# A change to a kernel

A Trainium2 kernel in raw Bass. Each change is traced through the code before it is run; then its result is given, and at the end why.

## The inputs

From the reference program:

~~~python
kernel_name = 'mk_vit_tower_cls_d2_tok_img768_r4_fc6875'
~~~

The reference program's inputs, by name, type and shape:

~~~text
x: float32 [8, 1, 256, 256]
cls_tok: float32 [1, 1, 192]
L0_tok_w: float32 [192, 1024]
L0_tok_b: float32 [192]
L0_attn_Wq: float32 [192, 192]
L0_attn_Wk: float32 [192, 192]
L0_attn_Wv: float32 [192, 192]
L0_attn_Wo: float32 [192, 192]
L0_ffn_w_fc: float32 [192, 6144]
L0_ffn_w_proj: float32 [6144, 192]
L0_ffn_w_gate: float32 [192, 8]
L1_attn_w_qkv: float32 [576, 192]
L1_attn_b_qkv: float32 [576]
L1_attn_w_proj: float32 [192, 192]
L1_attn_b_proj: float32 [192]
L1_ffn_router_w: float32 [16, 192]
L1_ffn_w1: float32 [192, 3072]
L1_ffn_w2: float32 [3072, 192]
~~~

## The kernel

This version passes the check below. Parts that the changes do not touch are left out, as marked.

~~~python
from contextlib import ExitStack
import concourse.bass as bass
from concourse import mybir
F32 = mybir.dt.float32
BF16 = mybir.dt.bfloat16
F32R = mybir.dt.float32r
I32 = mybir.dt.int32
ALU = mybir.AluOpType
ACT = mybir.ActivationFunctionType
X = mybir.AxisListType.X
XY = mybir.AxisListType.XY
B, D, PATCH = 8, 192, 64
S = PATCH + 1
KC, DC = 2, 96
DM = 2 * (D - 128)
NT = 5
HALF = 4 * S
NH, HD, HC = 12, 16, 6
TOKK = 8
EPS = 1e-5
HT = 128
# ... lines 22 to 29 left out
SLOT = 32
def build(nc, t):
    with ExitStack() as ctx:
        def sb(name, shape, dt=F32):
            return ctx.enter_context(nc.sbuf_tensor(name, shape, dt))
        def sem(name):
            return ctx.enter_context(nc.semaphore(name))
        PB = [ctx.enter_context(nc.psum_tensor(f"bank{i}", [128, 512], F32)) for i in range(8)]
        class Area:
            def __init__(self, name, words):
                self.raw, self.at, self.words = sb(name, [128, words]), 0, words
            def take(self, p, shape):
                n = 1
                for d in shape:
                    n *= d
                assert self.at + n <= self.words
                flat = self.raw[0:p, self.at:self.at + n]
                self.at += n
                names = "abcd"[:len(shape)]
                return flat.rearrange(f"p ({' '.join(names)}) -> p {' '.join(names)}", **dict(zip(names[1:], shape[1:])))
# ... lines 50 to 52 left out
        embed_in = embed_area.take(128, [TOKK, B * PATCH + D])
        patches, w_tok = embed_in[:, :, 0:B * PATCH], embed_in[:, :, B * PATCH:]
        tok_bias = sb("tok_bias", [128, D])
        score_area = Area("score_area", ROWS * S)
        attn1_area = Area("attn1_area", 3 * KC * B * S + B * D + 2 * B * S + 8 * D)
        hidden_area = Area("hidden_area", ROWS * S)
        w_l0 = score_area.take(DC, [4, KC, D])
        w_gate0 = sb("w_gate0", [128, KC, E0])
        w_gate1 = sb("w_gate1", [128, KC, E1])
        ident = sb("ident", [128, 128])
        ident_bf = sb("ident_bf", [128, 128], BF16)
        head_mask = sb("head_mask", [DC, HC])
        cls_mask = sb("cls_mask", [DC, KC, SLOT])
        h = sb("h", [128, NT, D])
        xn = sb("xn", [128, NT, 128 + DM])
        xt = sb("xt", [128, KC, B * S])
        bn6 = sb("bn6", [128, NT, 6])
        mv = sb("mv", [128, NT, 2])
        var_eps = sb("var_eps", [128, NT])
        std = sb("std", [128, NT])
        rstd = sb("rstd", [128, NT])
# ... lines 74 to 81 stand in the diff
        first_root = sb("first_root", [128, 1])
        rsum = sb("rsum", [128, NT])
        rinv = sb("rinv", [128, NT])
        left = sb("left", [128, NT, E1])
        comb0 = sb("comb0", [128, NT, E0])
        comb1 = sb("comb1", [128, NT, E1])
        raw_area = Area("raw_area", 2 * (KC * T0 * HT + T0 * D))
        fc_raw = raw_area.take(128, [2, KC, T0 * HT])
        pj_raw = raw_area.take(128, [2, T0, D])
        fc_hi = sb("fc_hi", [128, 2, KC, T0 * HT], F32R)
        fc_lo = sb("fc_lo", [128, 2, KC, T0 * HT], F32R)
        pj_parts = sb("pj_parts", [128, 2, T0, 2 * D], F32R)
        pj_head = [pj_parts[:, :, :, 0:128], pj_parts[:, :, :, 2 * D - 128:2 * D]]
        pj_tail = [pj_parts[:, :, :, 128:D], pj_parts[:, :, :, D:2 * D - 128]]
        pj_tails = pj_parts[:, :, :, 128:2 * D - 128]
        xt_hi = sb("xt_hi", [128, KC, B * S], F32R)
        xt_lo = sb("xt_lo", [128, KC, B * S], F32R)
# ... lines 99 to 105 stand in the diff
        xn_words = xn[:].rearrange("p i d -> p (i d)")
        tok_w = [tok_w_b[:, 0], tok_w_b[:, 1], xn_words[:, 0:B * S], xn_words[:, B * S:2 * B * S]]
        comb_t = sb("comb_t", [128, B * S])
        row_pick = sb("row_pick", [128, E0 + E1])
        zeros = sb("zeros", [128, HALF], BF16)
        comb_dram = [nc.dram_tensor(f"comb{y}_dram", (n, B * S), F32).ap() for y, n in enumerate((E0, E1))]
        fold = sb("fold", [128, DM // 2])
        wq_raw = attn1_area.take(DC, [8, D])
        wq_amax = sb("wq_amax", [DC, 8])
        wq_scale = sb("wq_scale", [DC, 8])
        wq_inv = sb("wq_inv", [DC, 8])
        wq_int = score_area.take(DC, [8, D])
        w_qkv_t = sb("w_qkv_t", [DC, KC, 6 * DC], F32R)
        w_proj_t = sb("w_proj_t", [DC, KC, D], BF16)
        b_qkv = sb("b_qkv", [DC, 6])
        b_proj = sb("b_proj", [128, D])
        proj_scale = sb("proj_scale", [128, D])
        attn1_area.again()
        qkv = attn1_area.take(DC, [6, B, S])
        qkv_int = sb("qkv_int", [DC, 6, B, S], BF16)
        k_heads = attn1_area.take(DC, [6, B * S]).rearrange("p a b -> p (a b)").bitcast(BF16).rearrange(
# ... lines 127 to 129 left out
        for area in (embed_area, raw_area, score_area, attn1_area, hidden_area):
            area.again()
        v_pairs = embed_area.take(128, [4, NH, 2, HD + 1])
        neg_n = embed_area.take(128, [ROWS, S // 2 + 1]).rearrange("p r s -> p (r s)").bitcast(BF16)[:, 0:ROWS * S].rearrange(
            "p (r s) -> p r s", s=S)
        pow2 = raw_area.take(128, [ROWS, S])
        v1_flat = raw_area.take(S, [B, D])
        o1 = embed_area.take(128, [4, NH, HD])
        sc = score_area.take(128, [ROWS, S])
        quot = hidden_area.take(128, [ROWS, S // 2 + 1]).rearrange("p r s -> p (r s)").bitcast(BF16)[:, 0:ROWS * S].rearrange(
            "p (r s) -> p r s", s=S)
        e_t = attn1_area.take(128, [4 * HC, 128])
        e_cls = attn1_area.take(S, [2, 128])
        v_raw = attn1_area.take(LR, [B, HC, HD])
        v_last = attn1_area.take(LR, [4, NH, 2, HD + 1])
        e_last = hidden_area.take(LR, [4, 128])
# ... lines 146 to 166 left out
        def col(name, n=1):
            if name not in columns:
                columns[name] = (sum(w for _, w in columns.values()), n)
                assert sum(w for _, w in columns.values()) <= 80
            at, w = columns[name]
            return c[:, at:at + w]
        def colp(name, p, i=0):
            at, _ = columns[name]
# ... lines 175 to 183 left out
        w_l0_in = sem("w_l0_in")
# ... lines 185 to 187 left out
        bq_in = sem("bq_in")
        raw_in = [sem(f"raw_in{s}") for s in range(2)]
        w_hi_done = [sem(f"w_hi_done{s}") for s in range(2)]
        w_lo_done = [sem(f"w_lo_done{s}") for s in range(2)]
        dve_done = sem("dve_done")
        act_done = sem("act_done")
        tok_mm = sem("tok_mm")
        ident_ready = sem("ident_ready")
        mv_ready = sem("mv_ready")
        eps_ready = sem("eps_ready")
        std_ready = sem("std_ready")
        rstd_ready = sem("rstd_ready")
        shift_ready = sem("shift_ready")
        xn_act = sem("xn_act")
        xn_dve = sem("xn_dve")
# ... lines 203 to 219 stand in the diff
        gate_turn = sem("gate_turn")
        soft_in = sem("soft_in")
        soft_exp = sem("soft_exp")
        comb_ready = sem("comb_ready")
        comb_mm = sem("comb_mm")
        comb_t_ready = sem("comb_t_ready")
        xhi_ready = sem("xhi_ready")
        xlo_ready = sem("xlo_ready")
        comb_t_zero = sem("comb_t_zero")
        zeros_ready = sem("zeros_ready")
        comb_out = sem("comb_out")
        tok_w_in = [sem(f"tok_w_in{k}") for k in range(4)]
        entry_mm = [sem(f"entry_mm{n}") for n in range(2)]
        entry_out = [sem(f"entry_out{n}") for n in range(2)]
        weighted = [sem(f"weighted{n}") for n in range(2)]
# ... lines 235 to 292 left out
        def tile_tokens(fm, kc, i):
            return fm[:, kc, i * 128:i * 128 + rows(i)]
        def pairs(cols):
            return cols.rearrange("p (i q) -> p i q", q=2 * S)
        def cls_cols(cols):
            return pairs(cols)[:, :, 0:2 * S:2 * S - 1]
        def patch_at(b):
            return 1 if b % 2 == 0 else 0
        def half(fm, kc, n):
            return fm[:, kc, 4 * n:4 * n + 4, :]
        def xt_half(kc, n):
            return xt[0:DC, kc, n * HALF:(n + 1) * HALF]
        def chunk_rows(r):
            return 128 if r % 2 else DC
        def xt_patches(r, j, i):
            if r % 2 == 0:
                return pairs(xt[0:DC, j, :])[:, i:i + 2, 1:129]
            return xt[:, j, i * 128:(i + 2) * 128].rearrange("p (i q) -> p i q", i=2)
        def rows(i):
            return 128 if i < 4 else B
        CHUNKS = [(0, 14), (14, 26), (26, 38), (38, 50)]
        TURN_BANKS = [(1, 2), (3, 0), (1, 2), (3, 0)]
# ... lines 315 to 320 left out
        class Tile:
            def __init__(self, y, expert, turn, first, load, j):
                self.expert, self.turn, self.first, self.load, self.j = expert, turn, first, load, j
# ... lines 324 to 332 left out
        for tiles in TILES:
            order = [("h", 0), ("h", 1), ("w", 0)]
            for x in range(2, len(tiles)):
                order += [("w", tiles[x].turn)] * (tiles[x].first and tiles[x].made) + [("h", x)]
            ENTRIES.append(order)
        def entries_of(y, x):
            order = ENTRIES[y]
            at = order.index(("h", x))
            return order[at - 1:at + 1] if TILES[y][x].first and TILES[y][x].made else order[at:at + 1]
        def first_tile(y, turn):
            return next(x for x, tile in enumerate(TILES[y]) if tile.turn == turn)
        def weights_from_dram(y, turn):
            earlier = [(0, n) for n in range(MADE[0], E0)] + [(1, n) for n in range(MADE[1], E1)]
            return sum(n % 4 == turn % 4 for _, n in earlier[:earlier.index((y, turn)) + 1])
# ... lines 347 to 351 left out
        def _(sp):
            for k in range(TOKK):
                sp.dma_start(embed_in[:, k, :], t["embed_in"][k]).then_inc(tok_in[k], 16)
            sp.dma_start(w_l0[:], t["w_l0"]).then_inc(w_l0_in, 16)
# ... lines 356 to 393 left out
            for b in range(B):
                lo = (b % 2) * PATCH
                if b % 4 == 0:
                    sp.wait_ge(h_done, 4 + b // 4)
                sp.dma_start(t["out"][b, 1:S, :], h[lo:lo + PATCH, b // 2, :]).then_inc(out_done, 16)
# ... lines 399 to 402 left out
        def _(pool):
# ... lines 404 to 428 left out
            own = last_mask[:].unsqueeze(2)
            pool.wait_ge(consts_in, 80)
            for i in range(4):
                for b in range(2):
                    for q in range(2):
                        pool.tensor_tensor(v_last[:, i, q::2, b, 0:HD], v_raw[:, 2 * i + b], own[:, q::2].broadcast_to([LR, HC, HD]),
                                           ALU.mult).then_inc(v_last_ready, 1)
                pool.tensor_scalar(v_last[:, i, :, :, HD], own.broadcast_to([LR, NH, 2]), 1.0, 0.0, ALU.mult,
# ... lines 437 to 440 left out
            for n, (a, z) in enumerate(CHUNKS[:-1]):
# ... lines 442 to 445 left out
        def _(pe):
# ... lines 447 to 449 left out
            def transpose_x(r):
                for i in range(NT):
                    done, of = (xn_act, 2) if i % 2 else (xn_dve, 3)
                    pe.wait_ge(done, of * (r + r // 2) + (i // 2 + 1) * (1 + r % 2))
                    n = rows(i)
# ... lines 455 to 460 left out
            def fill(n, bank=7):
                for _ in range(n):
                    pe.matmul(PB[bank][:, 0:HALF], zeros[:, 0:128], zeros[:], start=True, stop=True, skip_group_check=True)
# ... lines 464 to 466 left out
            def mm_kc(out, lhs, rhs):
                for kc in range(KC):
                    last = pe.matmul(out, lhs(kc), rhs(kc), start=(kc == 0), stop=(kc == KC - 1))
                return last
            def gate(r, w, n):
                wait_xt(r)
                pe.wait_ge(gates_in, 48)
                for m in range(2):
                    mm_kc(PB[3 + m][0:n, 0:HALF], lambda kc: w[0:(128, DM // 2)[kc], kc, 0:n],
                          lambda kc: xt[0:(128, DM // 2)[kc], kc, m * HALF:(m + 1) * HALF]).then_inc(gate_mm, 1)
                fill(6)
                pe.wait_ge(gate_out, 2 * (r // 2 + 1))
                for i in range(NT):
                    last = pe.transpose(PB[5][0:rows(i), i * n:(i + 1) * n], logits_t[0:n, i * 128:i * 128 + rows(i)],
                                        ident[0:n, 0:n])
                last.then_inc(gate_turn, 1)
            def split3(out, lhs, rhs, start, stop):
                for n, (a, b) in enumerate(((0, 0), (0, 1), (1, 0))):
                    mm = pe.matmul(out, lhs[a], rhs[b], start=start and n == 0, stop=stop and n == 2,
                                   skip_group_check=True)
                return mm
            def comb_turn(layer, n_exp):
                pe.wait_ge(comb_ready, layer + 1)
                for i in range(NT):
                    n = rows(i)
# ... lines 492 to 503 left out
            def ffn(y, n_exp):
                tiles = TILES[y]
                def entry(kind, x):
# ... lines 507 to 509 left out
                    for n in range(2):
                        if k >= 2:
                            pe.wait_ge(entry_out[y], 2 * k - 3 + n)
                        out, tok = PB[PAIRS[k % 2][n]][:, 0:HALF], slice(n * HALF, (n + 1) * HALF)
# ... lines 514 to 526 left out
                def project(x):
# ... lines 528 to 530 left out
                    for n in range(2):
                        pe.wait_ge(hid_lo_ready[y], 2 * x + n + 1)
                        tok = slice(n * HALF, (n + 1) * HALF)
                        split3(PB[SUMS[n]][:, 0:HALF], (pj_head[0][:, s, j], pj_head[1][:, s, j]),
                               (hid_hi[:, x % 3, tok], hid_lo[:, x % 3, tok]), x == 0, True)
                        for part, hidden in enumerate((hid_hi, hid_lo)):
                            mm = pe.matmul(PB[SUMS[2 + n]][:, 0:HALF], pj_tails[:, s, j],
# ... lines 538 to 550 left out
            def turn_back(layer):
                for i in range(NT):
# ... lines 553 to 555 left out
                    out, at = PB[(0, 1, 6)[i // 2]][0:rows(i)], (i % 2) * D
                    pe.transpose(out[:, at:at + 128], tile_tokens(xt, 0, i), ident[:])
                    last = pe.matmul(out[:, at + 128:at + D], tile_tokens(xt, 1, i), fold[:], start=True, stop=True)
                    if i % 2 or i == 4:
                        last.then_inc(back_mm, 1)
            def statistics(r, stat, n, p):
                pe.wait_ge(stat_ready, r + 1)
                pe.transpose(PB[6][0:n, 0:p], stat, ident[0:p, 0:p]).then_inc(stat_t, 1)
                pe.wait_ge(red_ready, r + 1)
                pe.matmul(PB[7][:, 0:n], red[0:n, r:r + 1].broadcast_to([n, 128]), ident[0:n, 0:n],
                          start=True, stop=True).then_inc(stat_b, 1)
            for k in range(TOKK):
                pe.wait_ge(tok_in[k], 16)
                for i in range(4):
                    mm = pe.matmul(PB[i][:, 0:D], patches[:, k, i * 128:(i + 1) * 128], w_tok[:, k, :],
                                   start=(k == 0), stop=(k == TOKK - 1))
# ... lines 572 to 620 stand in the diff
            transpose_x(1)
            fill(4)
            gate(1, w_gate0, E0)
            wait_split_x(1)
            ffn(0, E0)
            turn_back(0)
            fill(34)
            transpose_x(2)
            fill(16)
            wait_split_x(2)
            for j in range(6):
                for n in range(2):
                    g = 2 * j + n
                    if g >= 8:
                        pe.wait_ge(qkv_ready, g - 7)
                    for kc in range(KC):
                        for part, x in enumerate((xt_hi, xt_lo)):
                            mm = pe.matmul(PB[g % 8][0:DC, 0:HALF], w_qkv_t[:, kc, j * DC:(j + 1) * DC],
                                           x[0:DC, kc, n * HALF:(n + 1) * HALF], start=kc + part == 0, stop=kc + part == 2)
                    mm.then_inc(qkv_mm, 1)
            statistics(0, stat_q[:].rearrange("p a j -> p (a j)"), 12, DC)
            def turn_v():
                own = [ident_bf[0:DC, 0:DC].rearrange("p (h q d) -> p h q d", q=2, d=HD)[:, :, q] for q in range(2)]
                pe.wait_ge(v_int_ready, 1)
                pe.wait_ge(ident_ready, 1)
                for n in range(2):
                    for what in range(3):
                        bank = PB[2 * what + n]
                        for b in range(4 * n, 4 * n + 4):
                            for kc in range(KC):
                                v = qkv_int[:, 4 + kc, b, :]
                                if what == 0:
                                    at = (b % 4) * D + kc * DC
                                    last = pe.transpose(bank[:, :].bitcast(BF16)[0:S, at:at + DC], v, ident_bf[0:DC, 0:DC])
                                else:
# ... lines 656 to 658 left out
                                    pe.matmul(bank[0:m, at:at + DC // 2], even, own[0], start=True, stop=True)
                                    last = pe.matmul(bank[m:z, at:at + DC // 2], odd, own[1], start=True, stop=True)
                        last.then_inc(v1_mm, 1)
            pe.wait_ge(q_cls_ready, 1)
            for b in range(B):
                lo = SLOT * (b % 4)
                last = mm_kc(PB[1][lo:lo + SLOT, (b // 4) * S:(b // 4 + 1) * S], lambda kc: q_cls[:, kc, b, :],
# ... lines 666 to 669 left out
            for i in range(4):
                for kc in range(KC):
# ... lines 672 to 674 left out
                    bank = PB[2 + g % 6]
                    for b in (2 * i, 2 * i + 1):
                        lo = (b % 2) * PATCH
                        last = pe.matmul(bank[lo:lo + PATCH, 0:HC * S], qkv_int[:, kc, b, patch_at(b):patch_at(b) + PATCH],
# ... lines 679 to 683 left out
            def turn_rows(c):
# ... lines 685 to 694 left out
                for g, bank in enumerate(TURN_BANKS[c]):
                    for k in ((0, 1, 2, 3), (4, 5))[g]:
                        at = (k % 4) * 128
                        last = pe.transpose(PB[bank][:, at:at + 128], flat[:, 2 * S * k + 1:2 * S * k + 129], ident[:])
                    if g:
                        for parity in range(2):
                            last = pe.matmul(PB[bank][32 * parity:32 * parity + HC, 256:384],
# ... lines 702 to 743 left out
            for i in range(NT):
                last = mm_kc(PB[3 + i // 2][0:rows(i), (i % 2) * D:(i % 2 + 1) * D],
                             lambda kc: tile_tokens(o1_t, kc, i), lambda kc: w_proj_t[:, kc, :])
                if i % 2 or i == 4:
                    last.then_inc(y1_mm, 1)
            statistics(3, stat_y[:], 4, 128)
            fill(50, 1)
            transpose_x(3)
            fill(4)
            gate(3, w_gate1, E1)
            wait_split_x(3)
            ffn(1, E1)
            turn_back(1)
        @block.scalar
        def _(act):
            def layernorm(r):
                if r == 0:
# ... lines 761 to 766 stand in the diff
                                   bias=shift[:, i:i + 1]).then_inc(xn_act, 1)
                    if r % 2:
                        act.activation(xn[:, i, D:], h[:, i, 128:D], ACT.Identity, scale=rstd[:, i:i + 1],
                                       bias=shift[:, i:i + 1]).then_inc(xn_act, 1)
                act.wait_ge(xt_mm, NT * r + 2)
                p = chunk_rows(r)
                for j in range(KC):
                    src = PB[0][0:p, :].rearrange("p (i j q) -> p i j q", i=2, j=2)[:, :, j]
                    act.activation(xt_patches(r, j, 0), src, ACT.Copy).then_inc(xt_act, 1)
                act.wait_ge(xt_mm, NT * r + 5)
                for j in range(KC):
                    to = (xt[:, j, 512:520].rearrange("p (i b) -> p i b", b=2) if r % 2
                          else cls_cols(xt[0:DC, j, :]))
                    act.activation(to, PB[2][0:p, j * B:(j + 1) * B].rearrange("p (i b) -> p i b", b=2),
                                   ACT.Copy).then_inc(xt_act, 1)
                if r:
                    act.wait_ge(xt_act, 4 * (r + 1))
                    act.wait_ge(xt_dve, 2 * (r + 1))
                    act.activation(xt_hi[0:p, 0, :], xt[0:p, 0, :], ACT.Copy).then_inc(xhi_ready, 1)
                    if r % 2:
                        k = DM // 2
                        act.activation(xt_hi[k:DM, 1, :], xt[k:DM, 1, :], ACT.Copy).then_inc(xhi_ready, 1)
                        act.activation(x_mix[0:k, :], xt[0:k, 1, :], ACT.Copy).then_inc(xhi_ready, 1)
                    else:
                        act.activation(xt_hi[0:p, 1, :], xt[0:p, 1, :], ACT.Copy).then_inc(xhi_ready, 1)
# ... lines 792 to 794 left out
            def turned_weights():
                for kc in range(KC):
                    act.wait_ge(wint_t_mm, kc + 1)
                    act.activation(w_qkv_t[:, kc, 0:4 * DC], PB[2 + kc][0:DC, 0:4 * DC], ACT.Copy).then_inc(wint_t_ready, 1)
                for kc in range(KC):
                    act.wait_ge(wint_t_mm, kc + 3)
                    act.activation(w_qkv_t[:, kc, 4 * DC:6 * DC], PB[4 + kc][0:DC, 0:2 * DC], ACT.Copy).then_inc(act_done, 1)
                    act.activation(w_proj_t[:, kc, :], PB[4 + kc][0:DC, 2 * DC:4 * DC], ACT.Copy).then_inc(wint_t_ready, 1)
                    act.activation(proj_scale[:, kc * DC:(kc + 1) * DC], PB[4 + kc][:, 4 * DC:5 * DC],
                                   ACT.Copy).then_inc(wint_t_ready, 1)
            def weights_hi(load, piece):
                s, w = load % 2, LOAD_TILES[load]
                act.wait_ge(raw_in[s], 32 * (load // 2 + 1))
                if piece < 2:
                    ins = act.activation(fc_hi[:, s, piece, 0:w * HT], fc_raw[:, s, piece, 0:w * HT], ACT.Copy)
                else:
                    ins = act.activation(pj_parts[:, s, 0:w, 0:D], pj_raw[:, s, 0:w, :], ACT.Copy)
                ins.then_inc(w_hi_done[s], 1)
            def ffn(y):
                tiles = TILES[y]
                def entry(kind, x):
                    k = ENTRIES[y].index((kind, x))
                    for n in range(2):
                        act.wait_ge(entry_mm[y], 2 * k + n + 1)
                        src, tok = PB[PAIRS[k % 2][n]][:, 0:HALF], slice(n * HALF, (n + 1) * HALF)
# ... lines 820 to 823 left out
                def hi_part(x):
                    for n in range(2):
                        act.wait_ge(weighted[y], 2 * x + n + 1)
                        tok = slice(n * HALF, (n + 1) * HALF)
                        act.activation(hid_hi[:, x % 3, tok], hid_w[:, x % 2, tok], ACT.Copy).then_inc(hid_hi_ready[y], 1)
# ... lines 829 to 841 left out
                            entry(*e)
                    hi_part(x)
                    next_weights(x)
            def comb_turned(layer, n_exp):
                if layer == 0:
                    act.wait_ge(comb_t_zero, 1)
                act.wait_ge(comb_mm, layer + 1)
                act.activation(comb_t[0:n_exp, 0:512], PB[2][0:n_exp, :], ACT.Copy).then_inc(comb_t_ready, 1)
                act.activation(comb_t[0:n_exp, 512:520], PB[3][0:n_exp, 0:B], ACT.Copy).then_inc(comb_t_ready, 1)
            def sums_out(layer):
                act.wait_ge(pj_mm[layer], len(TILES[layer]))
                for c in range(KC):
                    act.activation(xt[:, c, 0:HALF], PB[SUMS[2 * c]][:, 0:HALF], ACT.Copy).then_inc(sum_act, 1)
            act.wait_ge(eps_ready, 1)
            act.activation(first_root[:], eps_c[:], ACT.Sqrt)
# ... lines 857 to 888 stand in the diff
            ffn(0)
            sums_out(0)
            layernorm(2)
            act.wait_ge(bq_in, 32)
            for j in range(6):
                for n in range(2):
                    g = 2 * j + n
                    act.wait_ge(qkv_mm, g + 1)
                    act.activation(half(qkv, j, n), PB[g % 8][0:DC, 0:HALF].rearrange("p (b s) -> p b s", s=S),
                                   ACT.Identity, scale=wq_scale[:, j:j + 1], bias=b_qkv[:, j:j + 1]).then_inc(qkv_ready, 1)
            v = qkv[:, 4:6]
            act.wait_ge(s1_ready, 1)
            act.activation(v, v, ACT.Copy, scale=colp("s1_inv", DC)).then_inc(v_act, 1)
            act.wait_ge(v_act, 1)
            act.activation(v, v, ACT.Copy, bias=MAGIC).then_inc(v_act, 1)
            act.wait_ge(v_dve, 1)
            act.wait_ge(s2_ready, 1)
            act.activation(v, v, ACT.Copy, scale=colp("ratio", DC, 2)).then_inc(v_act, 1)
            act.wait_ge(k_int_ready, 1)
            for head in K_HEADS_ACT:
                act.activation(k_heads[:, :, :, head, :], qkv_int[:, 2:4], ACT.Copy,
                               scale=head_mask[:, head:head + 1]).then_inc(k_heads_act, 1)
            act.wait_ge(sc_mm, 1)
            act.activation(sc[:, 0:2, :], PB[1][:, 0:2 * S].rearrange("p (h s) -> p h s", s=S),
                           ACT.Copy).then_inc(sc_ready, 1)
            for g in range(8):
                act.wait_ge(sc_mm, g + 2)
                act.activation(sc[:, 2 + HC * g:2 + HC * (g + 1), :],
                               PB[2 + g % 6][:, 0:HC * S].rearrange("p (h s) -> p h s", s=S),
                               ACT.Copy).then_inc(sc_ready, 1)
            for n in range(2):
# ... lines 920 to 926 left out
                act.activation(v1_flat[:, 4 * n:4 * n + 4, :].rearrange("p b (h d) -> p b h d", h=NH), whole,
                               ACT.Copy).then_inc(v1_ready, 1)
# ... lines 929 to 931 left out
                for parity in range(2):
                    p = slice(64 * parity, 64 * parity + 64)
                    for i in range(2):
                        act.activation(v_pairs[p, 2 * n + i, parity::2, :, 0:HD].rearrange("p h b d -> p b h d"),
                                       of_pairs[p, 2 * i:2 * i + 2], ACT.Copy).then_inc(v1_ready, 1)
                act.wait_ge(v1_mm, 3 * n + 3)
                act.activation(v_raw[:, 4 * n:4 * n + 4], left_out, ACT.Copy).then_inc(v_raw_ready, 1)
            act.wait_ge(alpha_ready, 1)
            for n, (a, z) in enumerate(CHUNKS[:-1]):
                act.activation(sc[:, a:z, :], sc[:, a:z, :], ACT.Identity, scale=col("alpha"),
                               bias=col("magic")).then_inc(t_ready, 1)
            def quotient(n):
                a, z = CHUNKS[n]
                act.wait_ge(n_ready, n + 1)
                act.activation(quot[:, a:z, :], neg_n[:, a:z, :], ACT.Identity, scale=col("neg_inv_x0"),
# ... lines 947 to 951 left out
            def turned_rows(c, g):
                act.wait_ge(et_mm, 2 + 2 * c + g)
                bank, at = PB[TURN_BANKS[c][g]], HC * c + 4 * g
                n = (4, 2)[g]
                act.activation(e_t[:, at:at + n, :], bank[:, 0:n * 128].rearrange("p (r q) -> p r q", q=128),
                               ACT.Copy).then_inc(et_act, 1)
                if g:
                    act.wait_ge(e_last_zero, 1)
                    for p in (slice(0, HC), slice(32, 32 + HC)):
                        act.activation(e_last[p, c, :], bank[p, 256:384], ACT.Copy).then_inc(et_act, 1)
# ... lines 962 to 971 left out
            act.activation(pow2[:, a:z, :].bitcast(I32), quot[:, a:z, :], ACT.Copy, scale=-2.0 ** 23,
# ... lines 973 to 975 left out
            act.activation(e_cls[:], PB[0][0:S, 0:256].rearrange("p (r q) -> p r q", q=128),
                           ACT.Copy).then_inc(e_cls_ready, 1)
            turned_rows(0, 0)
            turned_rows(0, 1)
            square(3)
            turned_rows(1, 0)
            turned_rows(1, 1)
            turned_rows(2, 1)
            turned_rows(3, 1)
            for g in range(2):
                act.wait_ge(o1t_mm, g + 1)
                src = PB[1 + g][:, :].bitcast(BF16)[0:DC, 0:512].rearrange("p (i j q) -> p i j q", i=2, j=2)
                for kc in range(KC):
                    last = act.activation(o1_t[:, kc, 256 * g:256 * (g + 1)].rearrange("p (i q) -> p i q", i=2),
# ... lines 990 to 996 stand in the diff
            ffn(1)
            sums_out(1)
        @block.vector
        def _(dve):
            steps = [0]
            def then(ins):
                steps[0] += 1
                ins.then_inc(dve_done, 1)
                dve.wait_ge(dve_done, steps[0])
            def settle(ins):
                steps[0] += 1
                ins.then_inc(dve_done, 1)
            def token_stats(r, i):
                settle(dve.bn_stats(bn6[0:rows(i), i, :], h[0:rows(i), i, :]))
            def layernorm(r):
                dve.wait_ge(dve_done, steps[0])
                for i in range(NT):
                    last = dve.bn_aggr(mv[0:rows(i), i, :], bn6[0:rows(i), i, :])
                    if i < NT - 1:
# ... lines 1016 to 1027 left out
                for i in (0, 2, 4):
                    n = rows(i)
# ... lines 1030 to 1034 left out
                dve.wait_ge(xt_mm, NT * r + 4)
# ... lines 1036 to 1038 left out
            def logits_out(r, n):
                for m in range(2):
                    dve.wait_ge(gate_mm, 2 * (r // 2) + m + 1)
                    dve.tensor_copy(logits_t[0:n, m * HALF:(m + 1) * HALF], PB[3 + m][0:n, 0:HALF]).then_inc(gate_out, 1)
            def split_x(r, n=0):
                for j in range(KC):
# ... lines 1045 to 1048 left out
                    dve.tensor_tensor(xt_lo[rows_j, j, :], xt[rows_j, j, :], xt_hi[rows_j, j, :].bitcast(F32),
                                      ALU.subtract).then_inc(xlo_ready, 1)
            def route(r, n, k, out):
# ... lines 1052 to 1054 left out
                for i in range(NT):
                    settle(dve.max(logits[:, i, n:n + 8], logits[:, i, 0:n]))
                dve.wait_ge(dve_done, steps[0])
                dve.tensor_tensor(below[:, :, 0:n + 8], logits[:, :, 0:n + 8],
                                  logits[:, :, n:n + 1].broadcast_to([128, NT, n + 8]), ALU.subtract).then_inc(soft_in, 1)
# ... lines 1060 to 1062 left out
                for i in range(NT):
# ... lines 1064 to 1069 left out
                dve.tensor_tensor(out[:], out[:], rinv[:].unsqueeze(2).broadcast_to([128, NT, n]),
                                  ALU.mult).then_inc(comb_ready, 1)
            def weights_lo(load, piece):
                s, w = load % 2, LOAD_TILES[load]
                dve.wait_ge(w_hi_done[s], 3 * (load // 2) + piece + 1)
                if piece < 2:
                    lo, raw, hi = (fc[:, s, piece, 0:w * HT] for fc in (fc_lo, fc_raw, fc_hi))
                    dve.tensor_tensor(lo, raw, hi.bitcast(F32), ALU.subtract).then_inc(w_lo_done[s], 1)
                else:
                    for part, cols in ((pj_head, slice(0, 128)), (pj_tail, slice(128, D))):
                        dve.tensor_tensor(part[1][:, s, 0:w], pj_raw[:, s, 0:w, cols], part[0][:, s, 0:w].bitcast(F32),
                                          ALU.subtract).then_inc(w_lo_done[s], 1)
            def ffn(y, n_exp):
                tiles = TILES[y]
                for x in range(len(tiles)):
# ... lines 1085 to 1087 left out
                    elif tile.first:
                        dve.wait_ge(tok_w_in[tile.weights], 16 * weights_from_dram(y, tile.turn))
                    for n in range(2):
                        tok = slice(n * HALF, (n + 1) * HALF)
# ... lines 1092 to 1094 left out
                    for n in range(2):
                        tok = slice(n * HALF, (n + 1) * HALF)
# ... lines 1097 to 1100 left out
                    if j <= 2 and load + 1 < LOADS:
                        if j == 2 and load > E0 * y:
                            dve.wait_ge(pj_mm[y], tiles_to(y, load - 1))
                        weights_lo(load + 1, j)
            def add_sums(layer):
                dve.wait_ge(pj_mm[layer], len(TILES[layer]))
                for c in range(KC):
                    dve.tensor_copy(xt[:, c, HALF:2 * HALF], PB[SUMS[2 * c + 1]][:, 0:HALF]).then_inc(sum_dve, 1)
# ... lines 1109 to 1147 left out
            for i, k in enumerate((-LN2, EXP_B / EXP_A, EXP_C / EXP_A)):
# ... lines 1149 to 1155 left out
                settle(dve.tensor_tensor(h[:, i, :], PB[i][:, 0:D], tok_bias[:], ALU.add))
                if i:
                    dve.wait_ge(dve_done, steps[0] - 1)
                    token_stats(0, i - 1)
            token_stats(0, 4)
            dve.wait_ge(dve_done, steps[0])
            token_stats(0, 3)
            layernorm(0)
            dve.wait_ge(consts_in, 80)
            dve.tensor_copy(ident_bf[:], ident[:]).then_inc(ident_ready, 1)
            dve.wait_ge(dve_done, steps[0])
            dve.wait_ge(wq_in, 32)
            then(dve.tensor_reduce(wq_amax[:], wq_raw[:], X, ALU.max, apply_absolute_value=True))
            then(dve.tensor_scalar(wq_scale[:], wq_amax[:], 1.0 / 127.0, SMIN, ALU.mult, ALU.max))
            then(dve.reciprocal(wq_inv[:], wq_scale[:]))
# ... lines 1171 to 1187 stand in the diff
                hh = h[0:n, 2 * g:2 * g + w, :]
                then(dve.scalar_tensor_tensor(hh, PB[(6, 7, 0)[g]][0:n, 0:w * D].rearrange("p (i d) -> p i d", d=D), 0.1, hh,
                                              ALU.mult, ALU.add))
                for i in range(2 * g, 2 * g + w):
                    token_stats(1, i)
            layernorm(1)
            split_x(1, E0)
            route(0, E0, 2, comb0)
            ffn(0, E0)
            add_sums(0)
            layernorm(2)
            split_x(2)
            for j in range(6):
                dve.wait_ge(qkv_ready, 2 * j + 2)
                settle(dve.tensor_reduce(stat_q[:, 0, j:j + 1], qkv[:, j], XY, ALU.max))
# ... lines 1203 to 1253 left out
            for kc in range(KC):
                q = cls_cols(qkv_int[:, kc].rearrange("p b s -> p (b s)")).unsqueeze(3).broadcast_to([DC, 4, 2, SLOT])
                own = cls_mask[:, kc, :].unsqueeze(1).unsqueeze(1).broadcast_to([DC, 4, 2, SLOT])
                last = dve.tensor_tensor(q_cls[:, kc].rearrange("p (i b) m -> p i b m", b=2), q, own, ALU.mult)
# ... lines 1258 to 1353 left out
            def output(i):
# ... lines 1355 to 1357 left out
                for b in range(2):
                    lo = PATCH * b
                    settle(dve.tensor_tensor(o1[lo:lo + PATCH, i], acc[lo:lo + PATCH, :, b, 0:HD],
                                             o_inv[lo:lo + PATCH, i, :, b].unsqueeze(2).broadcast_to([PATCH, NH, HD]),
# ... lines 1362 to 1376 left out
            own = cls_mask[:, :, 0:NH].unsqueeze(1).broadcast_to([DC, B, KC, NH])
            then(dve.tensor_tensor(ocm, src, own, ALU.mult))
# ... lines 1379 to 1428 left out
            for n, i in enumerate((4, 0, 1, 2, 3)):
# ... lines 1430 to 1434 left out
            route(1, E1, 8, comb1)
            ffn(1, E1)
            add_sums(1)
def lay_out(np, x, cls_tok, L0_tok_w, L0_tok_b, L0_attn_Wq, L0_attn_Wk, L0_attn_Wv, L0_attn_Wo, L0_ffn_w_fc,
            L0_ffn_w_proj, L0_ffn_w_gate, L1_attn_w_qkv, L1_attn_b_qkv, L1_attn_w_proj, L1_attn_b_proj,
            L1_ffn_router_w, L1_ffn_w1, L1_ffn_w2):
    def chunks(w):
        return w.reshape(KC, DC, -1).transpose(1, 0, 2)
    def mixed(w):
        return np.stack([w[0:128], np.concatenate([w[128:], w[128:]])], axis=1)
    feature = np.arange(DC) // HD
    column = np.arange(SLOT) % NH
    a = {
        "embed_in": np.concatenate([x.reshape(B, 8, 32, 8, 32).transpose(2, 4, 0, 1, 3).reshape(TOKK, 128, B * PATCH),
# ... lines 1449 to 1455 stand in the diff
        "pj0": L0_ffn_w_proj.reshape(T0, 128, D, E0).transpose(3, 1, 0, 2),
        "w_qkv": L1_attn_w_qkv.reshape(6, DC, D).transpose(1, 0, 2),
        "w_proj": L1_attn_w_proj.reshape(KC, DC, D).transpose(1, 0, 2),
        "b_qkv": L1_attn_b_qkv.reshape(6, DC).T,
        "b_proj": L1_attn_b_proj,
        "fc1": mixed(L1_ffn_w1.reshape(D, 6, 512)).transpose(2, 0, 1, 3),
        "pj1": L1_ffn_w2.reshape(6, 4, 128, D).transpose(0, 2, 1, 3),
        "row_pick": np.concatenate([(np.arange(128)[:, None] == np.arange(n)).astype(np.float32) for n in (E0, E1)], axis=1),
        "ident": np.eye(128, dtype=np.float32),
        "fold": np.concatenate([np.eye(DM // 2, dtype=np.float32)] * 2),
        "head_mask": (feature[:, None] == np.arange(HC)).astype(np.float32),
        "cls_mask": (feature[:, None, None] + HC * np.arange(KC)[:, None] == column).astype(np.float32),
        "last_mask": (2 * (np.arange(LR)[:, None] % 32) + (np.arange(LR)[:, None] >= 32) == np.arange(NH)).astype(np.float32),
    }
    return {k: np.ascontiguousarray(v) for k, v in a.items()}
def kernel(**inputs):
    import numpy as np
    import concourse.bacc as bacc
    from concourse.bass_utils import run_bass_kernel_spmd
    arrays = lay_out(np, **{k: np.asarray(v) for k, v in inputs.items()})
# ... lines 1476 to 1482 left out
~~~

## The check

Each version is built for the chip and then run in the instruction-level simulator with its race detector on. The run must end, and the outputs must be finite and agree with the reference within bounds. A version can fail by a data race, a semaphore race, a deadlock, NaN or inf, wrong values, a read of memory that it has not written, or a refusal by the build. The simulator fills memory that was never written with NaN and refuses most reads of bytes that still belong to an earlier tile.

## Change 1, to the kernel above

~~~diff
--- before.py
+++ after.py
@@ -74,8 +74,10 @@
         newton = sb("newton", [128, NT])
         shift = sb("shift", [128, NT])
         eps_c = sb("eps_c", [128, 1])
-        q0, k0, o0 = (attn1_area.take(DC, [KC, B, S]) for _ in range(3))
-        v0 = attn1_area.take(S, [B, D])
+        z0 = attn1_area.take(DC, [KC, B, S])
+        w_qk, w_vo = (attn1_area.take(DC, [KC, D]) for _ in range(2))
+        u0 = attn1_area.take(S, [B, D])
+        a0_cls = attn1_area.take(S, [B, B])
         s0, a0 = (attn1_area.take(S, [B, S]) for _ in range(2))
         logits, below, probs = (sb(name, [128, NT, E1 + 8]) for name in ("logits", "below", "probs"))
         logits_t = sb("logits_t", [E1, B * S])
@@ -99,7 +101,6 @@
         x_mix = xt_lo[:, 1, :]
         hid_hi = sb("hid_hi", [128, 3, B * S], F32R)
         hid_lo = sb("hid_lo", [128, 3, B * S], F32R)
-        o0_cls = sb("o0_cls", [DC, KC, B])
         hid = hidden_area.take(128, [2, B * S])
         hid_w = hidden_area.take(128, [2, B * S])
         tok_w_b = hidden_area.take(128, [2, B * S])
@@ -203,17 +204,17 @@
         xt_mm = sem("xt_mm")
         xt_act = sem("xt_act")
         xt_dve = sem("xt_dve")
-        q0_mm = sem("q0_mm")
-        k0_mm = sem("k0_mm")
-        q0_ready = sem("q0_ready")
-        k0_ready = sem("k0_ready")
-        v0_mm = sem("v0_mm")
-        v0_ready = sem("v0_ready")
+        pair_mm = sem("pair_mm")
+        z0_mm = sem("z0_mm")
+        pair_ready = sem("pair_ready")
+        z0_ready = sem("z0_ready")
+        a0_cls_zero = sem("a0_cls_zero")
+        u0_mm = sem("u0_mm")
+        u0_ready = sem("u0_ready")
         s0_mm = sem("s0_mm")
         s0_ready = sem("s0_ready")
         a0_ready = sem("a0_ready")
-        o0_mm = sem("o0_mm")
-        o0_ready = sem("o0_ready")
+        a0_cls_ready = sem("a0_cls_ready")
         y0_mm = sem("y0_mm")
         gate_mm = sem("gate_mm")
         gate_out = sem("gate_out")
@@ -572,49 +573,47 @@
                     if k == TOKK - 1:
                         mm.then_inc(tok_mm, 1)
             pe.wait_ge(zeros_ready, 1)
-            fill(44)
+            fill(12)
+            pe.wait_ge(w_l0_in, 16)
+            for n, (first, second) in enumerate(((0, 1), (2, 3))):
+                for j in range(KC):
+                    mm_kc(PB[4 + n][0:DC, j * D:(j + 1) * D], lambda kc: w_l0[:, first, kc, j * DC:(j + 1) * DC],
+                          lambda kc: w_l0[:, second, kc, :]).then_inc(pair_mm, 1)
+            fill(10)
             pe.wait_ge(consts_in, 80)
             transpose_x(0)
             wait_xt(0)
-            pe.wait_ge(w_l0_in, 16)
-            for w, done in ((0, q0_mm), (1, k0_mm)):
-                for j in range(KC):
-                    for n in range(2):
-                        mm_kc(PB[4 * w + 2 * j + n][0:DC, 0:HALF], lambda kc: w_l0[:, w, kc, j * DC:(j + 1) * DC],
-                              lambda kc: xt_half(kc, n)).then_inc(done, 1)
+            pe.wait_ge(pair_ready, 1)
+            for j in range(KC):
+                for n in range(2):
+                    mm_kc(PB[2 * j + n][0:DC, 0:HALF], lambda kc: w_qk[:, kc, j * DC:(j + 1) * DC],
+                          lambda kc: xt_half(kc, n)).then_inc(z0_mm, 1)
+            pe.wait_ge(pair_ready, 2)
             for b in range(B):
-                if b % 2 == 0:
-                    pe.wait_ge(q0_ready, b // 2 + 1)
-                last = mm_kc(PB[b // 2][0:S, (b % 2) * D:(b % 2 + 1) * D], lambda kc: xt[0:DC, kc, b * S:(b + 1) * S],
-                             lambda kc: w_l0[:, 2, kc, :])
+                last = mm_kc(PB[4 + b // 2][0:S, (b % 2) * D:(b % 2 + 1) * D], lambda kc: xt[0:DC, kc, b * S:(b + 1) * S],
+                             lambda kc: w_vo[:, kc, :])
                 if b % 2:
-                    last.then_inc(v0_mm, 1)
-            pe.wait_ge(q0_ready, 4)
-            pe.wait_ge(k0_ready, 4)
+                    last.then_inc(u0_mm, 1)
+            pe.wait_ge(z0_ready, 4)
             for b in range(B):
-                last = mm_kc(PB[4 + b // 4][0:S, (b % 4) * S:(b % 4 + 1) * S], lambda kc: k0[:, kc, b, :],
-                             lambda kc: q0[:, kc, b, :])
+                last = mm_kc(PB[b // 4][0:S, (b % 4) * S:(b % 4 + 1) * S], lambda kc: z0[:, kc, b, :],
+                             lambda kc: xt[0:DC, kc, b * S:(b + 1) * S])
                 if b % 4 == 3:
                     last.then_inc(s0_mm, 1)
-            pe.wait_ge(v0_ready, 4)
-            for n in range(2):
-                pe.wait_ge(a0_ready, n + 1)
-                for j in range(KC):
-                    bank = PB[(6, 0)[n] + j]
-                    for b in range(4 * n, 4 * n + 4):
-                        last = pe.matmul(bank[0:DC, (b % 4) * S:(b % 4 + 1) * S], v0[:, b, j * DC:(j + 1) * DC],
-                                         a0[:, b, :], start=True, stop=True)
-                    last.then_inc(o0_mm, 1)
             pe.wait_ge(wint_ready, 1)
             turn_weights(0)
-            pe.wait_ge(o0_ready, 5)
-            o0_cols = o0.rearrange("p j b s -> p j (b s)")
-            for i in range(NT):
-                lhs = o0_cols[:, :, 2 * S * i + 1:2 * S * i + 129] if i < 4 else o0_cls
-                last = mm_kc(PB[(6, 7, 0)[i // 2]][0:rows(i), (i % 2) * D:(i % 2 + 1) * D],
-                             lambda kc: lhs[:, kc, :], lambda kc: w_l0[:, 3, kc, :])
-                if i % 2 or i == 4:
+            pe.wait_ge(u0_ready, 4)
+            for b in range(B):
+                pe.wait_ge(a0_ready, b // 4 + 1)
+                i, lo = b // 2, (b % 2) * PATCH
+                last = pe.matmul(PB[6 + i // 2][lo:lo + PATCH, (i % 2) * D:(i % 2 + 1) * D],
+                                 a0[:, b, patch_at(b):patch_at(b) + PATCH], u0[:, b, :], start=True, stop=True)
+                if b % 4 == 3:
                     last.then_inc(y0_mm, 1)
+            pe.wait_ge(a0_cls_ready, 2)
+            for b in range(B):
+                last = pe.matmul(PB[0][0:B, 0:D], a0_cls[:, b, :], u0[:, b, :], start=b == 0, stop=b == B - 1)
+            last.then_inc(y0_mm, 1)
             turn_weights(1)
             fill(20, 1)
             pe.wait_ge(wint_t_ready, 6)
@@ -761,6 +760,11 @@
                     act.wait_ge(eps_ready, 1)
                 act.wait_ge(mv_ready, r + 1)
                 act.activation(std[:], mv[:, :, 1], ACT.Sqrt, bias=eps_c[:]).then_inc(std_ready, 1)
+                if r == 0:
+                    for n, pair in enumerate((w_qk, w_vo)):
+                        act.wait_ge(pair_mm, 2 * n + 2)
+                        act.activation(pair[:], PB[4 + n][0:DC, 0:KC * D].rearrange("p (j d) -> p j d", d=D),
+                                       ACT.Copy).then_inc(pair_ready, 1)
                 act.wait_ge(shift_ready, r + 1)
                 for i in (1, 3):
                     act.activation(xn[:, i, 0:D], h[:, i, :], ACT.Identity, scale=rstd[:, i:i + 1],
@@ -857,32 +861,19 @@
             layernorm(0)
             for j in range(KC):
                 for n in range(2):
-                    act.wait_ge(q0_mm, 2 * j + n + 1)
-                    act.activation(half(q0, j, n), PB[2 * j + n][0:DC, 0:HALF].rearrange("p (b s) -> p b s", s=S),
-                                   ACT.Copy, scale=0.1).then_inc(q0_ready, 1)
+                    act.wait_ge(z0_mm, 2 * j + n + 1)
+                    act.activation(half(z0, j, n), PB[2 * j + n][0:DC, 0:HALF].rearrange("p (b s) -> p b s", s=S),
+                                   ACT.Copy).then_inc(z0_ready, 1)
             for piece in range(3):
                 weights_hi(0, piece)
             for g in range(4):
-                act.wait_ge(v0_mm, g + 1)
-                act.activation(v0[:, 2 * g:2 * g + 2, :], PB[g][0:S, 0:2 * D].rearrange("p (b d) -> p b d", d=D),
-                               ACT.Copy).then_inc(v0_ready, 1)
+                act.wait_ge(u0_mm, g + 1)
+                act.activation(u0[:, 2 * g:2 * g + 2, :], PB[4 + g][0:S, 0:2 * D].rearrange("p (b d) -> p b d", d=D),
+                               ACT.Copy).then_inc(u0_ready, 1)
             for n in range(2):
                 act.wait_ge(s0_mm, n + 1)
-                act.activation(s0[:, 4 * n:4 * n + 4, :], PB[4 + n][0:S, 0:HALF].rearrange("p (b s) -> p b s", s=S),
-                               ACT.Copy, scale=0.1).then_inc(s0_ready, 1)
-            for n in range(2):
-                for j in range(KC):
-                    act.wait_ge(o0_mm, 2 * n + j + 1)
-                    act.activation(half(o0, j, n), PB[(6, 0)[n] + j][0:DC, 0:HALF].rearrange("p (b s) -> p b s", s=S),
-                                   ACT.Copy).then_inc(o0_ready, 1)
-            act.wait_ge(o0_ready, 4)
-            for j in range(KC):
-                last = act.activation(o0_cls[:, j, :].rearrange("p (i b) -> p i b", b=2),
-                                      cls_cols(o0[:, j].rearrange("p b s -> p (b s)")), ACT.Copy)
-                if j == 0:
-                    last.then_inc(act_done, 1)
-            act.wait_ge(act_done, 1)
-            last.then_inc(o0_ready, 1)
+                act.activation(s0[:, 4 * n:4 * n + 4, :], PB[n][0:S, 0:HALF].rearrange("p (b s) -> p b s", s=S),
+                               ACT.Copy, scale=0.001).then_inc(s0_ready, 1)
             turned_weights()
             layernorm(1)
             softmax_exp(0, E0)
@@ -990,7 +981,7 @@
                                           src[:, :, kc], ACT.Copy)
                     if kc == 0:
                         last.then_inc(act_done, 1)
-                act.wait_ge(act_done, 4 + g)
+                act.wait_ge(act_done, 3 + g)
                 last.then_inc(o1t_ready, 1)
             layernorm(3)
             softmax_exp(1, E1)
@@ -1171,17 +1162,20 @@
             then(dve.tensor_tensor(wq_int[:], wq_raw[:], wq_inv[:].unsqueeze(2).broadcast_to([DC, 8, D]), ALU.mult))
             then(dve.tensor_scalar(wq_int[:], wq_int[:], MAGIC, MAGIC, ALU.add, ALU.subtract))
             dve.tensor_scalar(wq_int[:], wq_int[:], -128.0, 127.0, ALU.max, ALU.min).then_inc(wint_ready, 1)
-            for j in range(KC):
-                for n in range(2):
-                    dve.wait_ge(k0_mm, 2 * j + n + 1)
-                    dve.tensor_scalar(half(k0, j, n), PB[4 + 2 * j + n][0:DC, 0:HALF].rearrange("p (b s) -> p b s", s=S),
-                                      0.1, None, ALU.mult).then_inc(k0_ready, 1)
-            for piece in range(3):
+            dve.memset(a0_cls[:], 0.0).then_inc(a0_cls_zero, 1)
+            for piece in range(2):
                 weights_lo(0, piece)
             for n in range(2):
                 dve.wait_ge(s0_ready, n + 1)
                 s = s0[:, 4 * n:4 * n + 4, :]
                 dve.scalar_tensor_tensor(a0[:, 4 * n:4 * n + 4, :], s, 1.0, s, ALU.add, ALU.mult).then_inc(a0_ready, 1)
+            dve.wait_ge(a0_cls_zero, 1)
+            for n in range(2):
+                dve.wait_ge(a0_ready, n + 1)
+                own = a0_cls.rearrange("p b m -> p (b m)")[:, 4 * n * (B + 1):(4 * n + 3) * (B + 1) + 1:B + 1]
+                dve.tensor_copy(own.rearrange("p (i q) -> p i q", q=2),
+                                cls_cols(a0[:, 4 * n:4 * n + 4, :].rearrange("p b s -> p (b s)"))).then_inc(a0_cls_ready, 1)
+            weights_lo(0, 2)
             for g in range(3):
                 dve.wait_ge(y0_mm, g + 1)
                 n, w = (128, 2) if g < 2 else (B, 1)
@@ -1449,7 +1443,7 @@
                                     L0_tok_w.T.reshape(TOKK, 128, D)], axis=2),
         "tok_bias": L0_tok_b,
         "cls_tok": cls_tok.reshape(D),
-        "w_l0": np.stack([chunks(w.T) for w in (L0_attn_Wq, L0_attn_Wk, L0_attn_Wv, L0_attn_Wo)], axis=1),
+        "w_l0": np.stack([chunks(w) for w in (L0_attn_Wk, L0_attn_Wq, L0_attn_Wv, L0_attn_Wo.T)], axis=1),
         "w_gate0": mixed(L0_ffn_w_gate),
         "w_gate1": mixed(L1_ffn_router_w.T),
         "fc0": mixed(L0_ffn_w_fc.reshape(D, T0 * 128, E0)).transpose(3, 0, 1, 2),
~~~

### Trace

1. Hunks in order.
- Buffers: `q0,k0,o0,v0` go; `z0`, `w_qk`, `w_vo`, `u0`, `a0_cls` come, all in `attn1_area`. `o0_cls` goes.
- Semaphores: eight go, eight come (`pair_mm`, `z0_mm`, `pair_ready`, `z0_ready`, `a0_cls_zero`, `u0_mm`, `u0_ready`, `a0_cls_ready`).
- PE: weight products in banks 4 and 5, z0 in 0-3, u0 in 4-7, scores in 0 and 1, y in 6, 7 and 0.
- ACT: pair copies inside `layernorm(0)`; z0, u0, s0 evacuations; o0 and `o0_cls` work removed.
- ACT late: `act_done` wait 4+g becomes 3+g.
- DVE: k0 evacuation removed; `a0_cls` memset and diagonal copies added; `weights_lo(0, 2)` moved.
- Host: `w_l0` becomes Wk, Wq, Wv, Wo.T chunks.

2. Space. `attn1_area` has 3·1040+1536+1040+1536 = 7232 words. The new takes are z0 1040, pairs 768, u0 1536, a0_cls 64, s0+a0 1040, wq_raw 1536: 5984. The assert holds. The area's size is unchanged, so later takes after `again()` are unaffected.

3. Is the algebra the same? `chunks(w)` puts row kc·96+p of w on partition p. The pair product for n=0 is, at row j·96+m, the sum over e of Wk[e, row]·Wq[e, d], so `w_qk` holds M = Wk^T Wq. z0 uses lhsT `w_qk[:, kc, j*DC:...]`, giving M^T x. The score is z_s·x_t = x_s^T Wk^T Wq x_t = k_s·q_t, key on partitions as before. The old scaling was 0.1 three times; `scale=0.001` equals it.
For n=1 the product is the sum over e of Wv[e,c]·Wo[o,e], at [c, o]. u0 = x^T times that, so y = sum over s of a0[s,t]·u0[s,o], which is the old Wo(Va). v0 and o0 had no scale. The values agree up to fp32 rounding.

4. Pair matmuls. PE waits `w_l0_in` 16, then j=0 writes columns 0:192 and j=1 192:384 of bank 4; likewise bank 5. Does the second `start` harm the first half? The Trainium skill's PSUM page says `first_mm` clears bits and not data, and the j=0 group is already complete. ACT waits `pair_mm` 2, then 4, so each bank is finished before the read. DVE is meanwhile reading token banks 0-3, which are disjoint. The fills write bank 7, whose first other user is a later PE matmul.

5. Could the ACT wait inside `layernorm(0)` form a cycle? PE reaches the pairs needing only tokens, `zeros_ready` and `w_l0_in`; none of the printed waits need ACT's xn. ACT then proceeds to `shift_ready` and xn, and PE's `transpose_x(0)` follows. No cycle in the printed lines.

6. z0: PE waits `wait_xt(0)` (its body is left out) and `pair_ready` 1. Banks 2j+n are 0,1,2,3. The `z0_mm` value 2j+n+1 matches ACT's wait for the same bank. u0 waits `pair_ready` 2, so both pair banks are evacuated before b=0 writes bank 4. b=1 gives `u0_mm` 1 (bank 4), b=7 gives 4 (bank 7); ACT reads bank 4+g after g+1. Counts agree.

7. Scores: `z0_ready` 4 means banks 0-3 are all drained, then b=0..3 go to bank 0 and b=4..7 to bank 1, 260 columns each. ACT reads bank n after `s0_mm` n+1. ACT's order is z0, weights_hi, u0, s0; PE's is z0, u0, s0, and PE's scores need only `z0_ready`, which precedes. No circular wait.

8. `turn_weights(0)`, whose body is left out: ACT's waits `wint_t_mm` 1,2 read banks 2,3 and 3,4 read banks 4,5, so part 0 is taken to fill banks 2 and 3. These held z0, drained. Part 1 comes after `u0_ready` 4, so banks 4 and 5 are drained too. If part 0 touched bank 4 there would be a hazard, but the ACT order speaks against that.

9. y: for b=0 bank 6 rows 0:64 columns 0:192; b=1 rows 64:128; b=3 rows 64:128, columns 192:384, then `y0_mm` 1; b=7 finishes bank 7, `y0_mm` 2. Operands are a0 `[65, 64]` and u0 `[65, 192]`, both starting at partition 0; output starts at 0 or 64 are legal column tiles. `u0_ready` 4 drained banks 6 and 7. `patch_at` is 1 for even b and 0 for odd, which skips cls at 0 and 64. DVE reads `PB[(6, 7, 0)[g]]` after `y0_mm` g+1: matches.

10. Does the cls diagonal land rightly? Flat index for n=0 is 0,9,18,27; for n=1 it is 36,45,54,63, so a0_cls[:, b, b]. The source `cls_cols` takes offsets 0 and 129 of each 130, which is position 0 of the even b and 64 of the odd. The order (i q) is b order. Matmul b then adds only to row b of bank 0; `start` at b=0, `stop` at b=7, one bank, no group in between. Bank 0 held scores, which ACT drained before `s0_ready` 1, before a0, before `a0_cls_ready`.

11. Who writes a0_cls bytes? The DVE memset covers all 64 columns on 65 partitions; the copies wait `a0_cls_zero` 1 and `a0_ready` n+1, which covers the VectorE page's warning that same-engine read-after-write needs a wait. PE waits `a0_cls_ready` 2. Closed.

12. DVE order: memset, weights_lo pieces 0 and 1, a0, cls copies, weights_lo piece 2, y. Pieces wait `w_hi_done`, which ACT increments before s0. Piece 2 after a0 needs nothing from PE. `w_lo_done` totals are unchanged.

13. `act_done`: the o0_cls increment is gone. `turned_weights` gives 2; g=0 adds one: 3, g=1: 4. The wait 3+g matches. The old sum 1+2+1 = 4, which the old wait `4 + g` asks for at g=0, suggests that no hidden increment came earlier. A hidden wait elsewhere on `act_done` cannot be seen; PE's printed path to the qkv matmuls has none.

14. Area reuse. `qkv` later covers words 0-3120 and `k_heads` 3120-6240. Readers of z0, pairs, u0, a0, a0_cls are PE and DVE instructions preceding `y0_mm` and the residual; qkv writes follow through `xn`, `ffn(0)` and `qkv_mm`. wq_raw, now at 4448-5984, is read only by DVE before `wint_ready`, long before `k_int_ready`. `w_l0` is now read only early. The bank-1 `fill(20, 1)` comes after scores in bank 1 were drained through `a0_ready` 2.

15. Weighing: no fault found. Reassociated fp32 products could nudge a routing or rounding decision, a small risk, and left-out waits are another. The riskiest new access is the cls accumulation into bank 0 from a0_cls, closed by `pe.wait_ge(a0_cls_ready, 2)`. The forecast is that the version passes.

Verdict before the run: it passes the check (chance of passing: 86 in 100).

### Result

The version passed the check. It also gave the right result on a Trainium2 chip.

## Why change 1 passed

A near version deadlocked:

~~~text
DeadlockException: Deadlock detected!
simulate(): machine quiescent with 7 timeline(s) still parked — deadlock:
  Core 0: ACT waits for an instruction of its own.
  Core 0: ACT is stuck at I-3398 (EventSemaphore, just before kernel.py:980): act_done (Sem121) is 3 and must be >= 4. ACT I-3399 (Activation, kernel.py:980) would add 1, but comes 1 instruction after this wait, on the same engine.
  Core 0: PL is stuck at I-4992 (EventSemaphore, just after kernel.py:444): barrier_Pool_Activation_PE_DVE_SP_gather (Sem96) is 0 and must be >= 4. ACT I-4983 (Drain, just after kernel.py:858) would add 1, but comes 144 instructions after I-3398, where ACT is stuck; 3 more instructions would add to it.
[cut]
~~~

From that version to this one:

~~~diff
--- before.py
+++ after.py
@@ -982,5 +982,5 @@
                     if kc == 0:
                         last.then_inc(act_done, 1)
-                act.wait_ge(act_done, 4 + g)
+                act.wait_ge(act_done, 3 + g)
                 last.then_inc(o1t_ready, 1)
             layernorm(3)
~~~

The change deletes the `o0_cls` block, and with it one `act_done` increment and the wait `act.wait_ge(act_done, 1)`. `act_done` is a running count, so the constant in the later output-transpose loop had to drop too.

In the printed code, `turned_weights` adds 2, one per `kc`, and nothing printed adds to `act_done` before it. In the later loop, `kc == 0` adds 1 for each `g`. The count is therefore 3 at `g` 0 and 4 at `g` 1, exactly what `act.wait_ge(act_done, 3 + g)` asks for.

The near version kept `4 + g`. Its message says that `act_done` "is 3 and must be >= 4", and that the activation which "would add 1" comes after this wait on the same engine: likely the `kc == 0` activation of `g` 1. ACT waits for itself. Pool's stuck barrier is a consequence, since ACT's Drain lies behind the wait.

The rule comes from code and message together: a wait cannot be met by an increment that its own queue issues only after it.

The new data path also keeps its order. Banks 4 to 7 are drained before y and `turn_weights(1)` by `pe.wait_ge(u0_ready, 4)`, and the class rows are read only after `pe.wait_ge(a0_cls_ready, 2)`.

The trace in hindsight. The forecast was right. Step 13 decided it: 2 + 1 = 3 and then 4 against `3 + g`, where the old sum 1 + 2 + 1 = 4 matched `4 + g`. The near run's value of 3 confirms that count. Recounted: 7232 and 5984 words, diagonal indices 0 to 27 and 36 to 63, source offsets 0 and 129, `y0_mm` 1 to 3. Steps 6 (`wait_xt`), 8 (`turn_weights`) and 13 (other `act_done` waits) rested partly on left-out lines; step 5 was limited to printed ones. The pass settles these for the simulator, and also the rounding doubt of step 15 within the check's bounds. The result was also right on the chip.

To carry over. When a change deletes a block that increments a semaphore counted over the whole kernel, recount every later wait on it; here one lost `act_done` increment turns `4 + g` into a wait that ACT can never pass.
